# A change to a kernel

A Trainium2 kernel in raw Bass. Each change is traced through the code before it is run; then its result is given, and at the end why.

## The inputs

From the reference program:

~~~python
kernel_name = 'mk_flamingo_gated_d4_seqx_r8_9ae807'
~~~

The reference program's inputs, by name, type and shape:

~~~text
x: float32 [64, 64, 128]
ctx_768: float32 [64, 64, 96]
mask_BxS_bf1: bool [64, 64]
mask_BxS2_bf1: bool [64, 64]
g_xattn: float32 [4]
g_ffn: float32 [4]
L0_xattn_Wq: float32 [128, 1024]
L0_xattn_Wk: float32 [96, 1024]
L0_xattn_Wv: float32 [96, 1024]
L0_xattn_Wo: float32 [1024, 128]
L0_xattn_bo: float32 [128]
L0_ffn_Wg: float32 [128, 8]
L0_ffn_bg: float32 [8]
L0_ffn_W1: float32 [8, 128, 128]
L0_ffn_b1: float32 [8, 128]
L0_ffn_W2: float32 [8, 128, 128]
L0_ffn_b2: float32 [8, 128]
L1_xattn_Wq: float32 [128, 128]
L1_xattn_Wk: float32 [96, 128]
L1_xattn_Wv: float32 [96, 128]
L1_xattn_W_film_in: float32 [128, 256]
L1_xattn_b_film_in: float32 [256]
L1_xattn_W_film_out: float32 [128, 256]
L1_xattn_b_film_out: float32 [256]
L1_xattn_g_norm_in: float32 [128]
L1_xattn_b_norm_in: float32 [128]
L1_xattn_g_norm_out: float32 [128]
L1_xattn_b_norm_out: float32 [128]
L1_xattn_g_ffn: float32 [128]
L1_xattn_b_ffn: float32 [128]
L1_xattn_W1: float32 [128, 512]
L1_xattn_b1: float32 [512]
L1_xattn_W2: float32 [512, 128]
L1_xattn_b2: float32 [128]
L1_xattn_log_dt: float32 [128]
L1_xattn_A_re: float32 [128, 64]
L1_xattn_A_im: float32 [128, 64]
L1_xattn_C_re: float32 [128, 64]
L1_xattn_C_im: float32 [128, 64]
L1_xattn_D_skip: float32 [128]
L1_xattn_mod_gate: float32 []
L1_ffn_W1: float32 [128, 512]
L1_ffn_b1: float32 [512]
L1_ffn_W2: float32 [512, 128]
L1_ffn_b2: float32 [128]
L1_ffn_ln_gamma: float32 [128]
L1_ffn_ln_beta: float32 [128]
L1_ffn_Wr: float32 [128, 8]
L1_ffn_br: float32 [8]
L2_xattn_Wq: float32 [128, 512]
L2_xattn_Wk: float32 [96, 512]
L2_xattn_Wv: float32 [96, 512]
L2_xattn_Wout: float32 [512, 128]
L2_xattn_bout: float32 [128]
L2_ffn_w_gate: float32 [512, 128]
L2_ffn_w_up: float32 [512, 128]
L2_ffn_w_down: float32 [128, 512]
L3_xattn_Wq: float32 [128, 512]
L3_xattn_Wk: float32 [96, 512]
L3_xattn_Wv: float32 [96, 512]
L3_xattn_Wo: float32 [512, 128]
L3_xattn_bo: float32 [128]
L3_ffn_fast_b: float32 [16, 16]
L3_ffn_w_fc: float32 [512, 128]
L3_ffn_w_proj: float32 [128, 512]
L3_ffn_u: float32 [512, 16]
L3_ffn_v: float32 [16, 128]
L3_ffn_gate: float32 []
~~~

## The kernel

This version passes the check below. Parts that the changes do not touch are left out, as marked.

~~~python
from contextlib import ExitStack
import concourse.bass as bass
from concourse import mybir
ALU = mybir.AluOpType
ACT = mybir.ActivationFunctionType
AX = mybir.AxisListType
F32 = mybir.dt.float32
BF16 = mybir.dt.bfloat16
I32 = mybir.dt.int32
U8 = mybir.dt.uint8
P = 128
B, SEQ, D = 64, 64, 128
CTX, DC = 64, 96
TOK = B * SEQ
TILES = TOK // P
# ... lines 16 to 23 left out
        self.sem, self.base, self.end = sem, base, base + (total or 1)
    def at(self, count):
        return self.base + (max(count, 0) if isinstance(count, int) else count)
# ... lines 27 to 34 left out
        sem, base = self.spare.pop(0) if total and self.spare else (self.new(name), 0)
# ... lines 36 to 70 left out
def allocate(nc, ctx):
# ... lines 72 to 75 left out
    k.sem = k.semaphores.take
    k.ps = ctx.enter_context(nc.psum_tensor("ps", [P, 8, BANK], F32))
    k.x = k.sb("x_res", [P, TILES, D])
    k.ctxT = k.sb("ctxT", [P, TOK])
    k.ident = k.sb("ident", [P, P])
# ... lines 81 to 99 left out
        self.space, self.at, self.size = space, start, space.shape[1]
# ... lines 101 to 117 left out
def setup(k, io):
# ... lines 119 to 126 left out
    HALF, XA = TILES // 2, 8
# ... lines 128 to 139 left out
    def pool(e):
        nc.gpsimd.memset(k.ident[:], 0.0).then_inc(zero.sem, 1)
        e.wait_ge(zero.sem, zero.at(1))
        nc.gpsimd.affine_select(out=k.ident[:], in_=k.ident[:], compare_op=ALU.not_equal, fill=1.0, base=0,
# ... lines 144 to 154 left out
    def turn(n, bank):
        for j in range(4):
            last = nc.tensor.transpose(k.ps[0:DC, bank, j * P:(j + 1) * P], ctx_tok[:, 4 * n + j, :], k.ident[:])
        last.then_inc(turned.sem, 1)
    def lay(e, n, bank):
        e.wait_ge(turned.sem, turned.at(n + 1))
        nc.scalar.copy(k.ctxT[0:DC, n * BANK:(n + 1) * BANK], k.ps[0:DC, bank, :]).then_inc(laid.sem, 1)
# ... lines 162 to 192 left out
def attention_heads(k, io, weights, gate, rounds, ssm, late, route):
    nc = k.nc
    HEADS, DH, C = 16, 64, 8
    INNER = HEADS * DH
    SCALE = DH ** -0.5
    sem = lambda n, total=TILES: k.sem("a0_" + n, total)
# ... lines 199 to 225 left out
    ps = k.ps
# ... lines 227 to 247 left out
    def xn_turn(e, t, s):
        e.wait_ge(xn_done.sem, xn_done.at(t + 1))
        e.wait_ge(rounds.read.sem, rounds.read.at(t - 1))
        nc.tensor.transpose(ps[:, 3, 0:P], k.xn[:, s, 0, :], k.ident[:]).then_inc(xt_full.sem, 1)
# ... lines 252 to 300 left out
    def pe_step(e, t, s):
# ... lines 302 to 336 left out
        for c in range(C):
            last = nc.tensor.transpose(ps[:, 6 + c // 4, c % 4 * P:(c % 4 + 1) * P], PR[:, c, :, :], k.ident[:])
# ... lines 339 to 349 left out
    def keys_copy(e, t):
        for n in range(2):
            e.wait_ge(k_full.sem, k_full.at(2 * t + n + 1))
            nc.scalar.copy(KT[:, 4 * n:4 * n + 4, :], ps[:, n, :].rearrange("p (c j) -> p c j", c=4)).then_inc(k_laid.sem, 1)
    def xn_copy(e, t, s):
        e.wait_ge(xt_full.sem, xt_full.at(t + 1))
        nc.scalar.copy(k.xnT[:, s, 0:P], ps[:, 3, 0:P]).then_inc(xt_laid.sem, 1)
    def queries_copy(e, t):
        for n in range(2):
            e.wait_ge(q_full.sem, q_full.at(2 * t + n + 1))
            nc.scalar.copy(QT[:, 4 * n:4 * n + 4, :], ps[:, 2 + n, :].rearrange("p (c j) -> p c j", c=4)).then_inc(q_laid.sem, 1)
    def heads_copy(e, t):
        e.wait_ge(o_full.sem, o_full.at(t + 1))
        nc.scalar.copy(OT.rearrange("p b c q -> p b (c q)"), ps[:, 0:2, :]).then_inc(o_laid.sem, 1)
# ... lines 364 to 370 left out
    def act_step(e, t, s):
# ... lines 372 to 379 left out
        nc.scalar.copy(V.rearrange("p b c d -> p b (c d)"), ps[:, 6:8, :]).then_inc(v_laid.sem, 1)
# ... lines 381 to 405 left out
        nc.scalar.copy(two_banks(PT.rearrange("p c q -> p (c q)")), ps[:, 6:8, :]).then_inc(p_laid.sem, 1)
# ... lines 407 to 557 left out
def experts(k, io, name, top1, gate, loads, freed, weights, work, prepare=None, aside=None):
    nc = k.nc
    E, C = (8, 1) if top1 else (2, 4)
# ... lines 561 to 563 left out
    sem = lambda n, total=GROUPS: k.sem(f"{name}_{n}", total)
# ... lines 565 to 570 left out
    wt_full, wt_laid, b_full, x_done = sem("weightsT"), sem("weightsT_laid"), sem("bias_full"), sem("x_done")
# ... lines 572 to 591 left out
    ps = k.ps
    before = k.x_ready
# ... lines 594 to 606 left out
    def turn_x(e, n):
# ... lines 608 to 611 left out
        for j in range(GT):
            last = nc.tensor.transpose(ps[:, 5, j * P:(j + 1) * P], k.xn[:, 0, j, :], k.ident[:])
        last.then_inc(xt_full.sem, 1)
    def turn_router_in(e, n):
        e.wait_ge(ln2.out.sem, ln2.out.at(n + 1))
        e.wait_ge(xt_laid.sem, xt_laid.at(n + 1))
        for j in range(GT):
            last = nc.tensor.transpose(ps[:, 5, j * P:(j + 1) * P], k.xn[:, 1, j, :], k.ident[:])
# ... lines 620 to 627 left out
    def turn_logits(e, n):
        for j in range(GT):
            last = nc.tensor.transpose(ps[:, 6, j * NR:(j + 1) * NR], lT[0:NR, j * P:(j + 1) * P], k.ident[0:NR, 0:NR])
# ... lines 631 to 646 left out
    def bias_term(e, g):
        e.wait_ge(r_w.sem, r_w.at(g + 1))
        e.wait_ge(x_done.sem, x_done.at(g))
        for j in range(GT):
            last = nc.tensor.transpose(ps[0:E, 7, j * P:(j + 1) * P], wgt[:, j, :], k.ident[:])
        last.then_inc(wt_full.sem, 1)
    def bias_term2(e, g):
# ... lines 654 to 656 left out
        last.then_inc(b_full.sem, 1)
# ... lines 658 to 687 left out
    def act(e):
# ... lines 689 to 691 left out
        def copy_x(n):
            e.wait_ge(xt_full.sem, xt_full.at(n + 1))
            nc.scalar.copy(xnT, ps[:, 5, :]).then_inc(xt_laid.sem, 1)
# ... lines 695 to 704 left out
        def body(g, more):
            for u in range(U):
# ... lines 707 to 709 left out
                if u == 5:
                    e.wait_ge(wt_full.sem, wt_full.at(g + 1))
                    nc.scalar.copy(wT[0:E, :], ps[0:E, 7, :]).then_inc(wt_laid.sem, 1)
# ... lines 713 to 721 left out
    def dve(e):
# ... lines 723 to 777 left out
        def body(g, more):
# ... lines 779 to 796 left out
            e.wait_ge(b_full.sem, b_full.at(g + 1))
# ... lines 798 to 817 left out
class RoutedExperts:
    E, NR = 8, 8
    PARTS = 2
    HALF = TILES // PARTS
    BLOCKS = HALF + 8
    CHUNKS = BLOCKS // GT
    RING = 3
    def __init__(self, k, io):
        self.k, self.io, nc = k, io, k.nc
        self.spent = []
        def sem(n, total=None):
            taken = k.sem("f0_" + n, None)
            if total:
                self.spent.append((taken.sem, total))
                taken.end = total
            return taken
        T, C, H = TILES, self.PARTS * self.CHUNKS, self.PARTS
        self.zeroed, self.made = sem("zeroed", 1), sem("constants", 4)
        self.w_in, self.cleared = sem("w_loaded"), sem("rows_cleared")
        self.st_done, self.mv_done, self.ve_done, self.rs_done, self.xn_done = (sem("ln_" + n, T) for n in ("stats", "mv", "veps", "rstd", "xn"))
        self.xn_kept, self.xt_full, self.xt_laid = sem("xn_kept", T), sem("xnT_full", T), sem("xnT_laid", T)
        self.l_full, self.l_laid = sem("logits", T), sem("logits_laid", T)
# ... lines 840 to 850 left out
        self.wt_full, self.wt_laid, self.b_full, self.b_added = (sem(n, GROUPS) for n in ("weightsT", "weightsT_laid", "bias_full", "bias_added"))
        self.x_done = sem("x_done", T)
        self.n = 0
        E, H, K = self.E, self.HALF, self.BLOCKS
# ... lines 855 to 864 left out
        cv.at = 27200
# ... lines 866 to 964 left out
    def pool_constants(self, e, half):
        G, E = self.k.nc.gpsimd, self.E
# ... lines 967 to 1009 left out
    def pe_turn(self, e, u, s, place):
# ... lines 1011 to 1014 left out
        k.nc.tensor.transpose(place, self.xn[:, s, :], k.ident[:]).then_inc(self.xt_full.sem, 1)
    def act_turn(self, e, u, s, place):
        e.wait_ge(self.xt_full.sem, u + 1)
        self.k.nc.scalar.copy(self.xT[:, s, :], place).then_inc(self.xt_laid.sem, 1)
    def act_keep(self, e, u, s):
        e.wait_ge(self.xn_done.sem, u + 1)
        e.nop(nofuse=True)
        self.k.nc.scalar.copy(self.xn_all[:, u, :], self.xn[:, s, :]).then_inc(self.xn_kept.sem, 1)
# ... lines 1023 to 1025 left out
    def act_logits(self, e, u, place):
        e.wait_ge(self.l_full.sem, u + 1)
        e.nop(nofuse=True)
        self.k.nc.scalar.copy(self.logit[:, u, :], place).then_inc(self.l_laid.sem, 1)
# ... lines 1030 to 1046 left out
    def pe_rank(self, e, p, place):
        T, H, E = self.k.nc.tensor, self.HALF, self.E
        e.wait_ge(self.picked.sem, p + 1)
        T.matmul(place, self.ahead, self.oh[:, p, :, :].rearrange("p t e -> p (t e)"), start=True, stop=False, skip_group_check=True)
        for t in range(H):
            last = T.matmul(place[:, E * (t + 1):E * (H + 1)], self.every,
                            self.oh[:, p, t, :].unsqueeze(1).to_broadcast([P, H - t, E]), start=False, stop=(t == H - 1), skip_group_check=True)
        last.then_inc(self.ranked.sem, 1)
    def act_rank(self, e, p, place):
        e.wait_ge(self.ranked.sem, p + 1)
        self.k.nc.scalar.copy(self.counts[:, p, :, :].rearrange("p t e -> p (t e)"), place).then_inc(self.rank_laid.sem, 1)
# ... lines 1058 to 1116 left out
    def pe_chunks(self, e, p):
        T, ps, k = self.k.nc.tensor, self.k.ps, self.k
        def turn(c):
# ... lines 1120 to 1125 left out
            for j in range(GT):
                last = T.transpose(ps[:, n % 2, j * P:(j + 1) * P], self.rows_of(n)[:, j, :], k.ident[:])
            last.then_inc(self.st_full.sem, 1)
        def hidden(c):
# ... lines 1130 to 1133 left out
            for j in range(GT):
                last = T.matmul(ps[:, 2 + n % 2, j * P:(j + 1) * P], self.weights_of(n)[:, j, 0:D], self.rT[:, n % 2, j * P:(j + 1) * P],
                                start=True, stop=True)
            last.then_inc(self.h_full.sem, 1)
        def outputs(c):
# ... lines 1139 to 1141 left out
            for j in range(GT):
                last = T.matmul(ps[:, 4 + n % 2, j * P:(j + 1) * P], self.hT[:, n % 2, j * P:(j + 1) * P], self.weights_of(n)[:, j, D:2 * D],
# ... lines 1144 to 1153 left out
    def pe_bias(self, e, g):
        T, ps, k = self.k.nc.tensor, self.k.ps, self.k
        e.wait_ge(self.weighted.sem, GT * g // self.HALF + 1)
        e.wait_ge(self.wt_laid.sem, g)
        for j in range(GT):
            last = T.transpose(ps[0:self.E, 6, j * P:(j + 1) * P], self.wgt[:, GT * g + j, :], k.ident[:])
# ... lines 1160 to 1162 left out
        for j in range(GT):
            last = T.matmul(ps[:, 7, j * P:(j + 1) * P], self.wT[0:self.E, j * P:(j + 1) * P], self.b2[0:self.E, :], start=True, stop=True)
        last.then_inc(self.b_full.sem, 1)
    def pe(self, e):
        k, ps = self.k, self.k.ps
# ... lines 1168 to 1176 left out
    def act_chunks(self, e, p):
        S, ps = self.k.nc.scalar, self.k.ps
        def lay(c):
# ... lines 1180 to 1182 left out
            S.copy(self.rT[:, n % 2, :], ps[:, n % 2, :]).then_inc(self.sx_laid.sem, 1)
        def keep(c):
# ... lines 1185 to 1188 left out
            S.copy(self.out[:, n % 2, :, :].rearrange("p j d -> p (j d)"), ps[:, 4 + n % 2, :]).then_inc(self.o_laid.sem, 1)
# ... lines 1190 to 1205 left out
    def act_bias(self, e, g):
        e.wait_ge(self.wt_full.sem, g + 1)
        e.wait_ge(self.b_full.sem, g)
        self.k.nc.scalar.copy(self.wT[0:self.E, :], self.k.ps[0:self.E, 6, :]).then_inc(self.wt_laid.sem, 1)
    def act(self, e):
        k, ps = self.k, self.k.ps
# ... lines 1212 to 1215 left out
        k.nc.scalar.copy(self.logit[:, self.LAST:TILES, :].rearrange("p t e -> p (t e)"), ps[:, 0, 0:4 * self.E]).then_inc(self.l_laid.sem, 4)
# ... lines 1217 to 1221 left out
    def dve_bias(self, e, g):
        k = self.k
        e.wait_ge(self.b_full.sem, g + 1)
# ... lines 1225 to 1263 left out
        sem = lambda n: k.sem("ssm_" + n)
# ... lines 1265 to 1369 left out
        G, before, z2 = self.k.nc.gpsimd, self.Z[:, bass.ts(t - 1, 2), :, :], self.z2
# ... lines 1371 to 1398 left out
def attention_ssm(k, io, freed, route):
    nc = k.nc
    H, DH, KTOP, GATE, HID = 4, 32, 32, 1, 4
    SCALE = float(DH) ** -0.5
    MASKED, TAKEN = -1e38, -3e38
    sem = lambda n, total=TILES: k.sem("a1_" + n, total)
    io1 = {n[len("L1_xattn_"):]: v for n, v in io.items() if n.startswith("L1_xattn_")}
    before = k.x_ready
    ps = k.ps
    cv = Carve(k.arena)
    U = cv.f32(TILES, D)
    XS = cv.f32(TILES, D)
    FO = cv.f32(TILES, 2 * D)
    wq, wk, wv = cv.f32(P), cv.f32(P), cv.f32(P)
    wf = cv.f32(4 * D)
    wfraw = cv.f32(4 * D)
    bf = cv.f32(4 * D)
    w1 = cv.f32(HID * P)
    w2 = cv.f32(HID, D)
    rows = cv.f32(5, D)
    cols = cv.f32(2 + HID)
    mg = cv.f32(1)
    head_of = cv.f32(H)
    first_row = k.ssm.t2[:].rearrange("p a c n -> p (a c n)")[:, 0:P]
    mb = cv.f32(TILES, CTX)
    tmask = cv.f32(TILES)
    start_rings = cv.at
    mask8 = cv.f32(TILES * CTX // 4).bitcast(U8)
    tm8 = cv.f32(P // 4).bitcast(U8)
    tmf = cv.f32(P)
    cv.at = start_rings
    qT = cv.f32(2, P)
    kbd = cv.f32(2, 2, H, CTX)
    W = cv.f32(2, H, CTX)
    W2 = cv.f32(2, H, CTX)
    EX = cv.f32(2, H, CTX)
    m8 = cv.f32(4, H, 8)
    nm, sums, rec = cv.f32(2, H), cv.f32(2, H), cv.f32(2, H)
    vs = cv.f32(2, 2, D)
    aT = cv.f32(2, P)
    cT = cv.f32(2, P)
    F = cv.f32(2, 2 * D)
    cg = cv.f32(2, P)
    cv2 = Carve(k.arena, start_rings)
    hin = cv2.f32(GT * P)
    hT = cv2.f32(2, GT * P)
    w_in, w2_in, prep = sem("w_loaded", None), sem("masks_loaded", None), sem("prepared", 7)
    prep_p, prep_t, prep_tt = sem("prepared_pool", 1), sem("text_mask_turned", 1), sem("text_mask_laid", 1)
    ln_sems = [sem("ln_" + n) for n in ("stats", "mv", "veps", "rstd", "out")]
    ln_stats_done, ln_mv_done, _, ln_rstd_done, ln_out_done = ln_sems
    b_step, b_rstd, b_out = sem("ln2_step", 3 * TILES), sem("ln2_rstd"), sem("ln2_out")
    u_kept, c_laid = sem("u_kept"), sem("ctx_tile")
    xt_full, xt_laid, q_full, q_laid, k_full, k_laid = (sem(n) for n in ("xT_full", "xT_laid", "q_full", "q_laid", "k_full", "k_laid"))
    s_full, s_laid, s_masked, v_full, v_laid = (sem(n) for n in ("scores", "scores_laid", "masked", "v_full", "v_laid"))
    tk = sem("top", 16 * TILES)
    e_done, sel_done, n_step, a_done = sem("exp"), sem("selected"), sem("norm_step", 2 * TILES), sem("attn")
# ... lines 1455 to 1461 stand in the diff
    hid_full, hid_laid = sem("hid_full", HID * GROUPS), sem("hid_laid", HID * GROUPS)
    ht_full, ht_laid, o_full, o_added = (sem(n, GROUPS) for n in ("hinT_full", "hinT_laid", "ffn_full", "ffn_added"))
    z_step, x_done = sem("z_step", 2 * GROUPS), sem("x_done", GROUPS)
    k.x_ready = x_done
    lnC = GroupNorm(k, "a1_lnC", 0, lambda g, j: XS[:, 4 * g + j, :], lambda g, j: k.xn[:, 0, j, :])
    lnD = GroupNorm(k, "a1_lnD", 1, lambda g, j: XS[:, 4 * g + j, :], lambda g, j: XS[:, 4 * g + j, :])
    def flat(v):
        return v.rearrange("p h j -> p (h j)")
    def more(t, ahead):
        return not isinstance(t, int) or t + ahead < TILES
    loads = [
        (wq, io1["Wq"]), (wk[0:DC, :], io1["Wk"]), (wv[0:DC, :], io1["Wv"]),
        (wfraw[:, 0:2 * D], io1["W_film_in"]), (wfraw[:, 2 * D:], io1["W_film_out"]),
        (bf[0:1, 0:2 * D], io1["b_film_in"].rearrange("(a n) -> a n", a=1)),
        (bf[0:1, 2 * D:], io1["b_film_out"].rearrange("(a n) -> a n", a=1)),
        (w1, io1["W1"]), (w2, io1["W2"].rearrange("(c p) d -> p c d", p=P)),
        (rows[:, 0, :], io1["g_norm_in"].rearrange("(a n) -> a n", a=1).partition_broadcast(P)),
        (rows[:, 1, :], io1["b_norm_in"].rearrange("(a n) -> a n", a=1).partition_broadcast(P)),
        (rows[:, 2, :], io1["g_norm_out"].rearrange("(a n) -> a n", a=1).partition_broadcast(P)),
        (rows[:, 3, :], io1["b_norm_out"].rearrange("(a n) -> a n", a=1).partition_broadcast(P)),
        (rows[0:1, 4, :], io1["b2"].rearrange("(a n) -> a n", a=1)),
        (cols[:, 0:1], io1["g_ffn"].rearrange("(p a) -> p a", a=1)),
        (cols[:, 1:2], io1["b_ffn"].rearrange("(p a) -> p a", a=1)),
        (cols[:, 2:2 + HID], io1["b1"].rearrange("(c p) -> p c", p=P)),
        (mg, io1["mod_gate"].rearrange("(a n) -> a n", a=1).partition_broadcast(P)),
    ]
    READY = 16 * len(loads)
    ctx_mask = io["mask_BxS2_bf1"].rearrange("(t b) j -> b t j", b=2)
    masks = [(mask8[b * SEQ:(b + 1) * SEQ, :].rearrange("p (t j) -> p t j", j=CTX), ctx_mask[b:b + 1].partition_broadcast(SEQ)) for b in range(2)]
    masks.append((tm8[0:TILES, :], io["mask_BxS_bf1"].rearrange("b s -> (b s)").rearrange("(t p) -> t p", p=P)))
    def sp(e):
        e.wait_ge(freed.sem, freed.end)
        with nc.allow_non_contiguous_dma(reason="per-channel columns are small"):
            for dst, src in loads:
                e.dma_start(dst, src).then_inc(w_in.sem, 16)
            for dst, src in masks:
                if len(src.shape) == 4:
                    src = src.rearrange("p a t j -> p (a t) j")
                e.dma_start(dst, src).then_inc(w2_in.sem, 16)
    def ctx_copy(t, s):
        nc.gpsimd.tensor_copy(cg[:, s, :], k.ctxT[:, bass.ts(t, P)]).then_inc(c_laid.sem, 1)
    def rstd(e, ln, t, s, slot):
        e.wait_ge(ln[1].sem, ln[1].at(t + 1))
        nc.gpsimd.tensor_tensor(k.veps[:, slot, s:s + 1], k.mv[:, slot, s, 1:2], k.eps[:, 0:1], ALU.add).then_inc(ln[2].sem, 1)
        e.wait_ge(ln[2].sem, ln[2].at(t + 1))
        nc.gpsimd.tensor_tensor(k.rstd[:, slot, s:s + 1], k.veps[:, slot, s:s + 1], k.half[:, 0:1], ALU.pow).then_inc(ln[3].sem, 1)
    def modulate(e, t, s):
        e.wait_ge(f_laid.sem, f_laid.at(t + 1))
        e.nop(nofuse=True)
        nc.gpsimd.tensor_tensor(XS[:, t, :], XS[:, t, :], F[:, s, 0:D], ALU.mult).then_inc(xs_step.sem, 1)
        e.wait_ge(xs_step.sem, xs_step.at(t + 1))
        e.nop(nofuse=True)
        nc.gpsimd.tensor_tensor(XS[:, t, :], XS[:, t, :], F[:, s, D:2 * D], ALU.add).then_inc(xs_done.sem, 1)
# ... lines 1515 to 1528 left out
    def norm_in(e, t):
        e.wait_ge(b_out.sem, b_out.at(t + 1))
        e.nop(nofuse=True)
        nc.gpsimd.tensor_tensor(XS[:, t, :], XS[:, t, :], rows[:, 0, :], ALU.mult).then_inc(l2_step.sem, 1)
        e.wait_ge(l2_step.sem, l2_step.at(2 * t + 1))
        e.nop(nofuse=True)
        nc.gpsimd.tensor_tensor(XS[:, t, :], XS[:, t, :], rows[:, 1, :], ALU.add).then_inc(l2_step.sem, 1)
# ... lines 1536 to 1538 left out
        e.nop(nofuse=True)
        nc.gpsimd.tensor_tensor(W[:, s, :, :], W[:, s, :, :], mb[:, t, :].unsqueeze(1).to_broadcast([P, H, CTX]), ALU.add).then_inc(s_masked.sem, 1)
    def pool_step(e, t, s):
        o = 1 - s
        if more(t, 1):
            mask_scores(e, t + 1, o)
        if more(t, 2):
            keep_u(e, t + 2, s)
        if more(t, 2):
            norm_in(e, t + 2)
        if more(t, 2):
            e.wait_ge(v_full.sem, v_full.at(t + 1))
            e.nop(nofuse=True)
            ctx_copy(t + 2, s)
        if more(t, 4):
            rstd(e, ln_sems, t + 4, s, 0)
            e.wait_ge(b_out.sem, b_out.at(t + 3))
            rstd_u(e, t + 4, s)
        if not (isinstance(t, int) and t == 0):
            modulate(e, t - 1, o)
        if isinstance(t, int) and t < 8:
            route.pool_pair(e, t)
    def tail_sum(e, engine, g, step, done, n):
        yg = XS[:, bass.ts(g, GT), :]
        fo = FO[:, bass.ts(g, GT), :]
        engine.tensor_tensor(yg, yg, fo[:, :, 0:D], ALU.mult).then_inc(step.sem, 1)
        e.wait_ge(step.sem, step.at(2 * n + 1))
        e.nop(nofuse=True)
        engine.tensor_tensor(yg, yg, fo[:, :, D:2 * D], ALU.add).then_inc(step.sem, 1)
        e.wait_ge(step.sem, step.at(2 * n + 2))
        e.nop(nofuse=True)
        engine.tensor_tensor(yg, yg, U[:, bass.ts(g, GT), :], ALU.add).then_inc(done.sem, 1)
    def pool(e):
        e.wait_ge(route.o_full.sem, route.PARTS * route.CHUNKS)
        e.wait_ge(prep_p.sem, prep_p.at(1))
        e.wait_ge(prep_tt.sem, prep_tt.at(1))
        e.wait_ge(w_in.sem, w_in.at(READY))
        for t in range(2):
            ctx_copy(t, t)
        for t in range(2):
            rstd(e, ln_sems, t, t, 0)
            rstd_u(e, t, t)
        for t in range(2):
            keep_u(e, t, t)
        for t in (2, 3):
            rstd(e, ln_sems, t, t % 2, 0)
            e.wait_ge(b_out.sem, b_out.at(t - 1))
            rstd_u(e, t, t % 2)
        norm_in(e, 0)
        norm_in(e, 1)
        mask_scores(e, 0, 0)
        late_tiles(e, lambda t, s: pool_step(e, t, s))
# ... lines 1591 to 1597 stand in the diff
        lnC.pool_rstd(e, 0)
        lnC.pool_rstd(e, 1)
        pool_sum(2)
        def body(g, _):
            if group_ahead(g, 2):
                lnC.pool_rstd(e, g + 2)
            if group_ahead(g, 3):
                pool_sum(g + 3)
            lnD.pool_rstd(e, g)
        pipelined_groups(e, body, tail=3)
    def dve_prep(e):
        e.wait_ge(w_in.sem, w_in.at(READY))
        e.wait_ge(w2_in.sem, w2_in.at(48))
        V = nc.vector
        V.tensor_scalar(mb.rearrange("p t j -> p (t j)"), mask8, -1.0, -MASKED, ALU.add, ALU.mult).then_inc(prep_p.sem, 1)
        V.memset(wk[DC:P, :], 0.0)
        V.memset(wv[DC:P, :], 0.0)
        V.memset(first_row, 0.0)
        V.memset(head_of[:], 0.0).then_inc(prep.sem, 1)
        e.wait_ge(prep.sem, prep.at(1))
        for h in range(H):
            V.memset(head_of[h * DH:(h + 1) * DH, h:h + 1], 1.0)
        V.memset(first_row[0:1, :], 1.0)
        V.tensor_scalar(wf, wfraw, mg, None, ALU.mult).then_inc(prep.sem, 1)
        V.tensor_scalar(bf[0:1, :], bf[0:1, :], mg[0:1, :], None, ALU.mult).then_inc(prep.sem, 1)
        V.tensor_scalar(rows[:, 2:4, :], rows[:, 2:4, :], k.gates[:, GATE:GATE + 1], None, ALU.mult).then_inc(prep.sem, 1)
        V.tensor_scalar(tmf[0:TILES, :], tm8[0:TILES, :], 1.0 / H, None, ALU.mult).then_inc(prep.sem, 1)
        e.wait_ge(prep.sem, prep.at(5))
        bfv = bf[0:1, :].rearrange("p (a b d) -> p a b d", a=2, b=2)
        V.tensor_scalar(bfv[:, :, 0, :], bfv[:, :, 0, :], 1.0, None, ALU.add).then_inc(prep.sem, 1)
        e.wait_ge(prep.sem, prep.at(6))
        V.tensor_copy(wfraw[0:1, :], bf[0:1, :]).then_inc(prep.sem, 1)
        e.wait_ge(prep_t.sem, prep_t.at(1))
        V.tensor_copy(tmask, ps[:, 0, 0:TILES]).then_inc(prep_tt.sem, 1)
        e.wait_ge(prep.sem, prep.at(7))
        e.wait_ge(prep_p.sem, prep_p.at(1))
    def topk_round(e, t, s, r):
        V = nc.vector
        src = W if r == 0 else W2
        before_round = 16 * t + 4 * r
        for half in range(2):
            if r > 0:
                e.wait_ge(tk.sem, tk.at(before_round - 1 + half))
                e.nop(nofuse=True)
            for h in (2 * half, 2 * half + 1):
                ins = V.max(m8[:, r, h, :], src[:, s, h, :])
            ins.then_inc(tk.sem, 1)
        for half in range(2):
            e.wait_ge(tk.sem, tk.at(before_round + 1 + half))
            e.nop(nofuse=True)
            for h in (2 * half, 2 * half + 1):
                ins = V.match_replace(W2[:, s, h, :], m8[:, r, h, :], src[:, s, h, :], TAKEN)
# ... lines 1650 to 1661 left out
        e.wait_ge(ln_stats_done.sem, ln_stats_done.at(t + 1))
        e.nop(nofuse=True)
        nc.vector.bn_aggr(k.mv[:, 0, s, :], k.stat[:, 0, s, :]).then_inc(ln_mv_done.sem, 1)
    def dve_step(e, t, s):
        V = nc.vector
        o = 1 - s
        if isinstance(t, int) and 2 <= t < 10:
            route.dve_pair(e, t - 2)
        if isinstance(t, int) and t == 10:
            e.wait_ge(before.sem, before.end)
        e.wait_ge(s_masked.sem, s_masked.at(t + 1))
        e.nop(nofuse=True)
        topk_round(e, t, s, 0)
        if more(t, 4):
            stats_a(e, t + 4, s)
        topk_round(e, t, s, 1)
        if more(t, 3):
            e.wait_ge(u_kept.sem, u_kept.at(t + 2))
            e.nop(nofuse=True)
            e.wait_ge(xt_full.sem, xt_full.at(t + 2))
            e.wait_ge(b_out.sem, b_out.at(t + 2))
            norm_a(e, t + 3, o)
        topk_round(e, t, s, 2)
        if more(t, 4):
            aggregate_a(e, t + 4, s)
        topk_round(e, t, s, 3)
        e.wait_ge(e_done.sem, e_done.at(t + 1))
        e.wait_ge(tk.sem, tk.at(16 * t + 16))
        V.scalar_tensor_tensor(flat(EX[:, s, :, :]), flat(W2[:, s, :, :]), TAKEN, flat(EX[:, s, :, :]), ALU.is_equal, ALU.mult).then_inc(sel_done.sem, 1)
        e.wait_ge(sel_done.sem, sel_done.at(t + 1))
        V.tensor_reduce(sums[:, s, :], EX[:, s, :, :], AX.X, ALU.add).then_inc(n_step.sem, 1)
        e.wait_ge(n_step.sem, n_step.at(2 * t + 1))
        V.reciprocal(rec[:, s, :], sums[:, s, :]).then_inc(n_step.sem, 1)
    def dve(e):
        V = nc.vector
        dve_prep(e)
        e.wait_ge(before.sem, route.HALF)
        for t in range(4):
            s = t % 2
            stats_a(e, t, s)
            if t > 1:
                e.wait_ge(b_rstd.sem, b_rstd.at(t - 1))
            aggregate_a(e, t, s)
            if t == 2:
                e.wait_ge(b_out.sem, b_out.at(1))
                e.wait_ge(u_kept.sem, u_kept.at(1))
                e.wait_ge(xt_full.sem, xt_full.at(1))
            if t < 3:
                norm_a(e, t, s)
                e.wait_ge(ln_out_done.sem, ln_out_done.at(t + 1))
        late_tiles(e, lambda t, s: dve_step(e, t, s))
        k.perturb(e)
# ... lines 1714 to 1720 stand in the diff
        for g in range(2):
            if g == 0:
                e.wait_ge(y0_done.sem, y0_done.at(1))
            else:
                e.wait_ge(y_done.sem, y_done.at(1))
            lnC.dve_stats(g)
            lnC.dve_aggregate(e, g, False)
            e.wait_ge(ht_full.sem, ht_full.at(g))
            lnC.dve_apply(e, g, g)
        def add_to_x(g):
            yg, xg = XS[:, bass.ts(g, GT), :], k.x[:, bass.ts(g, GT), :]
            e.wait_ge(lnD.out.sem, lnD.out.at(g + 1))
            e.nop(nofuse=True)
            V.tensor_tensor(yg, yg, rows[:, 2, :].unsqueeze(1).to_broadcast([P, GT, D]), ALU.mult).then_inc(z_step.sem, 1)
            e.wait_ge(z_step.sem, z_step.at(2 * g + 1))
            e.nop(nofuse=True)
            V.tensor_tensor(yg, yg, rows[:, 3, :].unsqueeze(1).to_broadcast([P, GT, D]), ALU.add).then_inc(z_step.sem, 1)
            e.wait_ge(z_step.sem, z_step.at(2 * g + 2))
            e.nop(nofuse=True)
            V.tensor_tensor(xg, xg, yg, ALU.add).then_inc(x_done.sem, 1)
        def body(g, _):
            ahead = group_ahead(g, 2)
            if ahead:
                e.wait_ge(y_done.sem, y_done.at(g + 2))
                e.nop(nofuse=True)
                lnC.dve_stats(g + 2)
                e.wait_ge(lnC.stats.sem, lnC.stats.at(g + 3))
                e.nop(nofuse=True)
                lnC.dve_aggregate(e, g + 2, True)
            e.wait_ge(o_full.sem, o_full.at(g + 1))
            yg = XS[:, bass.ts(g, GT), :]
            V.tensor_tensor(yg, ps[:, 3, :].rearrange("p (j d) -> p j d", j=GT), yg, ALU.add).then_inc(o_added.sem, 1)
            if ahead:
                e.wait_ge(ht_full.sem, ht_full.at(g + 2))
                lnC.dve_apply(e, g + 2, g + 2)
            e.wait_ge(o_added.sem, o_added.at(g + 1))
            e.nop(nofuse=True)
            lnD.dve_stats(g)
            e.wait_ge(lnD.stats.sem, lnD.stats.at(g + 1))
            e.nop(nofuse=True)
            lnD.dve_aggregate(e, g, True)
            if not (isinstance(g, int) and g == 0):
                add_to_x(g - 1)
            lnD.dve_apply(e, g, g)
        pipelined_groups(e, body, tail=3)
        add_to_x(GROUPS - 1)
    def act_keys(e, t, s):
        e.wait_ge(k_full.sem, k_full.at(t + 1))
        for h in range(H):
            last = nc.scalar.activation(kbd[:, s, :, h, :], ps[:, 2, 0:P].rearrange("p (b j) -> p b j", b=2), ACT.Copy,
                                        scale=head_of[:, h:h + 1])
        last.then_inc(k_laid.sem, 1)
    def act_query(e, t, s):
        e.wait_ge(q_full.sem, q_full.at(t + 1))
        nc.scalar.copy(qT[:, s, :], ps[:, 1, 0:P]).then_inc(q_laid.sem, 1)
    def act_norm_u(e, t, s):
# ... lines 1777 to 1779 left out
        nc.scalar.activation(XS[:, t, :], k.xn[:, s, 0, :], ACT.Copy, scale=k.rstd[:, 1, s:s + 1]).then_inc(b_out.sem, 1)
# ... lines 1781 to 1787 left out
    def act_scores(e, t, s):
# ... lines 1789 to 1791 left out
        nc.scalar.copy(flat(W[:, s, :, :]), ps[:, 3, 0:H * CTX]).then_inc(s_laid.sem, 1)
    def act_step(e, t, s):
# ... lines 1794 to 1797 left out
        e.wait_ge(v_full.sem, v_full.at(t + 1))
        nc.scalar.copy(vs[0:CTX, s, :, :].rearrange("p b d -> p (b d)"), ps[0:CTX, 4, 0:2 * D]).then_inc(v_laid.sem, 1)
        if film:
            act_scale(e, t - 1, o)
        if more(t, 2):
            e.wait_ge(xt_full.sem, xt_full.at(t + 3))
            nc.scalar.copy(k.xnT[:, s, 0:P], ps[:, 0, 0:P]).then_inc(xt_laid.sem, 1)
            act_keys(e, t + 2, s)
        if film:
            e.wait_ge(a_full.sem, a_full.at(t))
            nc.scalar.copy(aT[0:CTX, o, :], ps[0:CTX, 5, 0:P]).then_inc(a_laid.sem, 1)
        e.wait_ge(nm_done.sem, nm_done.at(t + 1))
        for h in range(H):
            last = nc.scalar.activation(EX[:, s, h, :], W[:, s, h, :], ACT.Exp, bias=nm[:, s, h:h + 1], scale=SCALE)
        last.then_inc(e_done.sem, 1)
        if film:
            e.wait_ge(c_full.sem, c_full.at(t))
            nc.scalar.copy(cT[:, o, :], ps[:, 6, 0:P]).then_inc(cT_laid.sem, 1)
        if more(t, 2):
            act_query(e, t + 2, s)
        if more(t, 3):
            act_norm_u(e, t + 3, o)
        if film:
            act_film(e, t - 1, o)
    def act_film(e, t, s):
        e.wait_ge(xs_done.sem, xs_done.at(t))
        e.wait_ge(f_full.sem, f_full.at(t + 1))
        e.nop(nofuse=True)
        nc.scalar.copy(F[:, s, :], ps[:, 7, 0:2 * D])
        nc.scalar.copy(FO[:, t, :], ps[:, 7, 2 * D:4 * D]).then_inc(f_laid.sem, 1)
    def act_last_film(e, t, s):
        act_scale(e, t, s)
        e.wait_ge(a_full.sem, a_full.at(t + 1))
        nc.scalar.copy(aT[0:CTX, s, :], ps[0:CTX, 5, 0:P]).then_inc(a_laid.sem, 1)
        e.wait_ge(c_full.sem, c_full.at(t + 1))
        nc.scalar.copy(cT[:, s, :], ps[:, 6, 0:P]).then_inc(cT_laid.sem, 1)
        act_film(e, t, s)
    def act(e):
        for c in range(2):
            e.wait_ge(route.stored[c].sem, 16 * route.CHUNKS)
        e.wait_ge(w_in.sem, w_in.at(READY))
        e.wait_ge(prep_p.sem, prep_p.at(1))
        e.wait_ge(prep_tt.sem, prep_tt.at(1))
        for t in range(2):
            act_norm_u(e, t, t)
            e.wait_ge(xt_full.sem, xt_full.at(t + 1))
            nc.scalar.copy(k.xnT[:, t, 0:P], ps[:, 0, 0:P]).then_inc(xt_laid.sem, 1)
            act_keys(e, t, t)
            act_query(e, t, t)
        act_norm_u(e, 2, 0)
        act_scores(e, 0, 0)
        pipelined_tiles(e, lambda t, s: act_step(e, t, s), tail=4)
# ... lines 1850 to 1857 stand in the diff
        turn_copy(0)
        def body(g, more_):
            for c in range(HID):
                e.wait_ge(hid_full.sem, hid_full.at(HID * g + c + 1))
                nc.scalar.activation(hT[:, c % 2, :], ps[:, 1 + c % 2, :], ACT.Gelu, bias=cols[:, 2 + c:3 + c]).then_inc(hid_laid.sem, 1)
            if more_:
                turn_copy(g + 1)
        pipelined_groups(e, body)
    T = nc.tensor
    def pe_turn(e, t, s):
        e.wait_ge(ln_out_done.sem, ln_out_done.at(t + 1))
        e.wait_ge(xt_laid.sem, xt_laid.at(t))
        T.transpose(ps[:, 0, 0:P], k.xn[:, s, 0, :], k.ident[:]).then_inc(xt_full.sem, 1)
    def pe_keys(e, t, s):
        e.wait_ge(k_laid.sem, k_laid.at(t))
        e.nop(nofuse=True)
        T.matmul(ps[:, 2, 0:P], wk, k.ctxT[:, bass.ts(t, P)], start=True, stop=True).then_inc(k_full.sem, 1)
    def pe_query(e, t, s):
        e.wait_ge(xt_laid.sem, xt_laid.at(t + 1))
        e.wait_ge(q_laid.sem, q_laid.at(t))
        T.matmul(ps[:, 1, 0:P], wq, k.xnT[:, s, 0:P], start=True, stop=True).then_inc(q_full.sem, 1)
    def pe_scores(e, t, s):
        e.wait_ge(q_laid.sem, q_laid.at(t + 1))
        e.wait_ge(k_laid.sem, k_laid.at(t + 1))
        e.wait_ge(s_laid.sem, s_laid.at(t))
        e.nop(nofuse=True)
        for b in range(2):
            last = T.matmul(ps[64 * b:64 * b + 64, 3, 0:H * CTX], qT[:, s, 64 * b:64 * b + 64], flat(kbd[:, s, b, :, :]), start=True, stop=True)
        last.then_inc(s_full.sem, 1)
    def pe_attn(e, t, s):
        e.wait_ge(a_done.sem, a_done.at(t + 1))
        e.wait_ge(a_laid.sem, a_laid.at(t))
        for h in range(H):
            last = T.matmul(ps[0:CTX, 5, 0:P], EX[:, s, h, :], k.ident[:], start=(h == 0), stop=(h == H - 1))
        last.then_inc(a_full.sem, 1)
    def pe_context(e, t, s):
        e.wait_ge(cT_laid.sem, cT_laid.at(t))
        e.wait_ge(a_laid.sem, a_laid.at(t + 1))
        e.nop(nofuse=True)
        for b in range(2):
            last = T.matmul(ps[:, 6, b * SEQ:(b + 1) * SEQ], vs[0:CTX, s, b, :], aT[0:CTX, s, b * SEQ:(b + 1) * SEQ], start=True, stop=True)
        last.then_inc(c_full.sem, 1)
    def pe_film_bias(e, t):
        e.wait_ge(f_laid.sem, f_laid.at(t))
        T.matmul(ps[:, 7, :], first_row, wfraw, start=True, stop=False)
    def pe_film(e, t, s):
        e.wait_ge(cT_laid.sem, cT_laid.at(t + 1))
        T.matmul(ps[:, 7, :], cT[:, s, :], wf, start=False, stop=True).then_inc(f_full.sem, 1)
    def pe_step(e, t, s):
        o = 1 - s
        film = not (isinstance(t, int) and t == 0)
        if more(t, 1):
            pe_scores(e, t + 1, o)
        e.wait_ge(c_laid.sem, c_laid.at(t + 1))
        e.wait_ge(v_laid.sem, v_laid.at(t))
        e.nop(nofuse=True)
        for b in range(2):
            last = T.matmul(ps[0:CTX, 4, b * D:(b + 1) * D], cg[:, s, b * CTX:(b + 1) * CTX], wv, start=True, stop=True)
        last.then_inc(v_full.sem, 1)
        if more(t, 2):
            pe_turn(e, t + 2, s)
            pe_keys(e, t + 2, s)
        if film:
            pe_film_bias(e, t - 1)
            pe_attn(e, t - 1, o)
            pe_context(e, t - 1, o)
        if more(t, 2):
            pe_query(e, t + 2, s)
        if film:
            pe_film(e, t - 1, o)
    def pe(e):
        e.wait_ge(w2_in.sem, w2_in.at(48))
        e.wait_ge(prep.sem, prep.at(5))
        T.transpose(ps[:, 0, 0:TILES], tmf[0:TILES, :], k.ident[0:TILES, 0:TILES]).then_inc(prep_t.sem, 1)
        e.wait_ge(prep.sem, prep.at(7))
        e.wait_ge(prep_p.sem, prep_p.at(1))
        e.wait_ge(prep_tt.sem, prep_tt.at(1))
        e.wait_ge(w_in.sem, w_in.at(READY))
        for t in range(2):
            pe_turn(e, t, t)
            pe_keys(e, t, t)
            pe_query(e, t, t)
        pe_scores(e, 0, 0)
        pipelined_tiles(e, lambda t, s: pe_step(e, t, s), tail=4)
        pe_film_bias(e, TILES - 1)
        pe_attn(e, TILES - 1, 1)
        pe_context(e, TILES - 1, 1)
        pe_film(e, TILES - 1, 1)
        for n in range(2):
            T.matmul(ps[:, 0, :], k.ident[:], wf, start=True, stop=True)
        e.wait_ge(f_laid.sem, f_laid.at(TILES))
        e.wait_ge(xs_done.sem, xs_done.at(TILES))
        e.wait_ge(k.ssm.toep_in.sem, 32)
        for q in range(0, 8, 2):
            for flip in range(2):
                for i in range(16):
                    for b in range(2):
                        bank = q + (b ^ flip)
                        d = 16 * bank + i
# ... lines 1957 to 1963 stand in the diff
                last = T.transpose(ps[:, 0, j * P:(j + 1) * P], k.xn[:, 0, j, :], k.ident[:])
            last.then_inc(ht_full.sem, 1)
        turn(0)
        def hidden(g, c):
            if c == 0:
                e.wait_ge(ht_laid.sem, ht_laid.at(g + 1))
            T.matmul(ps[:, 1 + c % 2, :], w1[:, c * P:(c + 1) * P], hin, start=True, stop=True).then_inc(hid_full.sem, 1)
        def outputs(g, c):
            e.wait_ge(hid_laid.sem, hid_laid.at(HID * g + c + 1))
            if c == 0:
                e.wait_ge(o_added.sem, o_added.at(g))
            for j in range(GT):
                T.matmul(ps[:, 3, j * P:(j + 1) * P], hT[:, c % 2, j * P:(j + 1) * P], w2[:, c, :],
                         start=(c == 0 and j == 0), stop=False, skip_group_check=True)
        def body(g, more_):
            hidden(g, 0)
            hidden(g, 1)
            outputs(g, 0)
            hidden(g, 2)
            outputs(g, 1)
            hidden(g, 3)
            if more_:
                turn(g + 1)
            outputs(g, 2)
            outputs(g, 3)
            for j in range(GT):
                last = T.matmul(ps[:, 3, j * P:(j + 1) * P], k.ones, rows[0:1, 4, :], start=False, stop=(j == GT - 1), skip_group_check=True)
            last.then_inc(o_full.sem, 1)
        pipelined_groups(e, body)
    return dict(sp=sp, pe=pe, act=act, dve=dve, pool=pool)
class Thresholds:
    BITS = 31
    def __init__(self, k, io):
        self.k, self.io = k, io
        sem = lambda n: k.sem("thr_" + n)
        self.w_in, self.ready, self.counted, self.total, self.read, self.step = (sem(n) for n in ("loaded", "ready", "counted", "totals", "totals_read", "step"))
        self.abs = k.sb("thr_abs", [P, 1024 + 8])
        self.hits = k.sb("thr_hits", [P, 2, 1024 + 8], BF16)
        self.need = k.sb("thr_need", [P, 8])
        self.count = k.sb("thr_count", [P, 8])
        self.cur = k.sb("thr_found", [P, 8], I32)
        self.cand = k.sb("thr_candidate", [P, 8], I32)
        self.bit = k.sb("thr_bit", [P, 8], I32)
        self.enough = k.sb("thr_enough", [P, 8], I32)
        self.sets = [(0, 512, P * 512), (512, 512, P * 512), (1024, 4, P * 4), (1028, 1, P)]
    def sp(self, e):
        io, a = self.io, self.abs
        with self.k.nc.allow_non_contiguous_dma(reason="biases are small"):
            e.dma_start(a[:, 0:512], io["L1_ffn_W1"]).then_inc(self.w_in.sem, 16)
            e.dma_start(a[:, 512:1024].rearrange("p (c d) -> p c d", c=4), io["L1_ffn_W2"].rearrange("(c p) d -> p c d", p=P)).then_inc(self.w_in.sem, 16)
            e.dma_start(a[:, 1024:1028], io["L1_ffn_b1"].rearrange("(c p) -> p c", p=P)).then_inc(self.w_in.sem, 16)
            e.dma_start(a[:, 1028:1029], io["L1_ffn_b2"].rearrange("(p a) -> p a", a=1)).then_inc(self.w_in.sem, 16)
    def dve_start(self, e):
# ... lines 2017 to 2050 left out
        for i, (at, n, _) in enumerate(self.sets):
# ... lines 2052 to 2065 left out
def ffn1(k, io, freed):
# ... lines 2067 to 2080 left out
    def prepare(k, io, v):
# ... lines 2082 to 2084 left out
        def dve(e):
# ... lines 2086 to 2110 left out
            perturb(v.b2[0:2, :], v.b2[0:2, :], a2[0:2, 0:D], 3, slice(0, 2), k.ident[0:2, 1:2])
# ... lines 2112 to 2136 left out
def decoder(k, io, weights, freed):
    nc, ps = k.nc, k.ps
# ... lines 2139 to 2144 left out
    HID = IC * P
# ... lines 2146 to 2149 left out
    before = k.x_ready
    sem = lambda n, total: k.sem("dec_" + n, total)
# ... lines 2152 to 2188 left out
    wf, wp, tf, tp = cv.f32(IC, D), cv.f32(HID), cv.f32(IC, D), cv.f32(HID)
# ... lines 2190 to 2224 left out
    def sp(e):
# ... lines 2226 to 2229 left out
        with nc.allow_non_contiguous_dma(reason="a 16 by 16 matrix, transposed"):
            for dst, src in (
                (wf, io["L3_ffn_w_fc"].rearrange("(c p) d -> p c d", p=P)), (wp, io["L3_ffn_w_proj"]),
# ... lines 2233 to 2242 left out
    def turn_xn(e, t, s):
        e.wait_ge(xn_done.sem, xn_done.at(t + 1))
        T_.transpose(ps[:, 1, 256:256 + P], xn[:, s, :], k.ident[:]).then_inc(xt_full.sem, 1)
# ... lines 2246 to 2264 left out
    def pe_weights(e, r):
# ... lines 2266 to 2274 left out
        if r == 5:
            e.wait_ge(w3_in.sem, w3_in.at(96))
            e.wait_ge(w2_laid.sem, w2_laid.at(3))
            for c in range(IC):
                last = T_.transpose(ps[0:R, 6, c * P:(c + 1) * P], un[:, c, :], k.ident[:])
# ... lines 2280 to 2285 left out
        if r == 8:
            e.wait_ge(w3_ready.sem, w3_ready.at(1))
            for i in range(2):
                for c in range(IC):
                    last = T_.transpose(ps[:, 6 + i, c * P:(c + 1) * P], tf[:, c, :] if i == 0 else tp[:, c * P:(c + 1) * P], k.ident[:])
# ... lines 2291 to 2300 left out
    def pe_step(e, t, r, b):
# ... lines 2302 to 2357 left out
        if turns_x(r):
# ... lines 2359 to 2361 left out
            for j in range(GT):
                last = T_.transpose(ps[:, 0, j * P:(j + 1) * P], k.xn[:, 0, j, :], k.ident[:])
            last.then_inc(x3_full.sem, 1)
        pe_weights(e, r)
        if 1 <= r < STEPS + 1:
# ... lines 2367 to 2369 left out
            for c in range(C):
                last = T_.transpose(ps[:, 2, c * P:(c + 1) * P], PR[:, o, c, :, :], k.ident[:])
# ... lines 2372 to 2414 left out
    def copy_xn(e, t, s):
        e.wait_ge(xt_full.sem, xt_full.at(t + 1))
        S.copy(xnT[:, s * P:(s + 1) * P], ps[:, 1, 256:256 + P]).then_inc(xt_laid.sem, 1)
    def copy_queries(e, t):
        e.wait_ge(q_full.sem, q_full.at(t + 1))
        S.copy(QT.rearrange("p c q -> p (c q)"), ps[:, 1, :]).then_inc(q_laid.sem, 1)
    def copy_keys(e, t):
        e.wait_ge(k_full.sem, k_full.at(t + 1))
        S.copy(KT.rearrange("p c q -> p (c q)"), ps[:, 0, :]).then_inc(k_laid.sem, 1)
    def copy_heads(e, t):
        e.wait_ge(o_full.sem, o_full.at(t - 1))
        S.copy(OT.rearrange("p b c q -> p b (c q)"), ps[:, 1:3, 0:256]).then_inc(o_laid.sem, 1)
    def copy_values(e, t, s):
        e.wait_ge(v_full.sem, v_full.at(t + 1))
        S.copy(VH[:, s, :, :, :].rearrange("p b c d -> p (b c d)"), ps[:, 5, :]).then_inc(v_laid.sem, 1)
# ... lines 2430 to 2435 left out
    def act_weights(e, r):
        if r == 4:
            e.wait_ge(w2_turned.sem, w2_turned.at(3))
            for i in range(3):
                S.copy(wT[:, i, :], bank16(6 + i % 2)[:, 512 * (i // 2):512 * (i // 2) + HID]).then_inc(w2_laid.sem, 1)
    def act_step(e, t, r, b):
# ... lines 2442 to 2468 left out
        if downs(r):
            e.wait_ge(ht_full.sem, ht_full.at(t - F2))
            S.copy(hT[:], bank16(0)[:, 0:HID]).then_inc(ht_laid.sem, 1)
        if turns_q(r):
            S.copy(qT[:], bank16(0)[:, 512:512 + GT * P]).then_inc(qt_laid.sem, 1)
        if turns_x(r):
            e.wait_ge(x3_full.sem, x3_full.at(b - 9))
            S.copy(x3T, ps[:, 0, :]).then_inc(x3_laid.sem, 1)
        act_weights(e, r)
        if 1 <= r < STEPS + 1:
            e.wait_ge(p_full.sem, p_full.at(t))
            S.copy(PT.rearrange("p c q -> p (c q)"), ps[:, 2, :]).then_inc(p_laid.sem, 1)
# ... lines 2481 to 2567 left out
    def dve_weights(e, r):
        if r == 0:
# ... lines 2570 to 2573 left out
            V.tensor_copy(identb[:], k.ident[:]).then_inc(w2_sum.sem, 1)
# ... lines 2575 to 2588 left out
        if r == 4:
            e.wait_ge(w3_in.sem, w3_in.at(96))
            V.tensor_reduce(s5[:, 0:IC], wf[:], AX.X, ALU.add, apply_absolute_value=True)
# ... lines 2592 to 2597 left out
        if r == 5:
            e.wait_ge(w3_step.sem, w3_step.at(3))
            for c in range(IC):
                V.tensor_scalar(tf[:, c, :], wf[:, c, :], i5[:, c:c + 1], ROUND, ALU.mult, ALU.add)
# ... lines 2602 to 2820 left out
~~~

## The check

Each version is built for the chip and then run in the instruction-level simulator with its race detector on. The run must end, and the outputs must be finite and agree with the reference within bounds. A version can fail by a data race, a semaphore race, a deadlock, NaN or inf, wrong values, a read of memory that it has not written, or a refusal by the build. The simulator fills memory that was never written with NaN and refuses most reads of bytes that still belong to an earlier tile.

## Change 1, to the kernel above

~~~diff
--- before.py
+++ after.py
@@ -1455,7 +1455,7 @@
     r_done = sem("recip_masked")
     a_full, a_laid, c_full, cT_laid, f_full, f_laid = (sem(n) for n in ("attnT_full", "attnT_laid", "cT_full", "cT_laid", "film_full", "film_laid"))
     xs_step, xs_done = sem("xs_step"), sem("xs_done")
-    b_full, b_laid = sem("conv_full", 8), sem("conv_laid", 8)
+    b_full, b_laid, b_last = sem("conv_full", 8), sem("conv_laid", 7), sem("conv_last_laid", 1)
     k.conv_done = b_full
     y_step, y_done = sem("y_step", 2 * GROUPS - 2), sem("y_done", GROUPS - 1)
     y0_step, y0_done = sem("y0_step", 2), sem("y0_done", 1)
@@ -1591,7 +1591,8 @@
         modulate(e, TILES - 1, 1)
         def pool_sum(g):
             tail_sum(e, nc.gpsimd, g, y_step, y_done, g - 1)
-        e.wait_ge(b_laid.sem, b_laid.at(8))
+        e.wait_ge(b_laid.sem, b_laid.at(7))
+        e.wait_ge(b_last.sem, b_last.at(1))
         e.wait_ge(f_laid.sem, f_laid.at(TILES))
         e.wait_ge(u_kept.sem, u_kept.at(TILES))
         pool_sum(1)
@@ -1714,7 +1715,8 @@
         for q in range(7):
             e.wait_ge(b_full.sem, b_full.at(q // 2 * 2 + 2))
             V.tensor_copy(XS[:, :, 16 * q:16 * q + 16], ps[:, q, :].rearrange("p (d t) -> p t d", t=TILES)).then_inc(b_laid.sem, 1)
-        e.wait_ge(b_laid.sem, b_laid.at(8))
+        e.wait_ge(b_laid.sem, b_laid.at(7))
+        e.wait_ge(b_last.sem, b_last.at(1))
         e.wait_ge(f_laid.sem, f_laid.at(TILES))
         e.wait_ge(u_kept.sem, u_kept.at(TILES))
         tail_sum(e, V, 0, y0_step, y0_done, 0)
@@ -1850,8 +1852,9 @@
         act_last_film(e, TILES - 1, 1)
         nc.scalar.activation(k.preload[:], k.half[:, 0:1], ACT.Gelu)
         e.wait_ge(b_full.sem, b_full.at(8))
-        nc.scalar.copy(XS[:, :, 112:128], ps[:, 7, :].rearrange("p (d t) -> p t d", t=TILES)).then_inc(b_laid.sem, 1)
-        e.wait_ge(b_laid.sem, b_laid.at(8))
+        nc.scalar.copy(XS[:, :, 112:128], ps[:, 7, :].rearrange("p (d t) -> p t d", t=TILES)).then_inc(b_last.sem, 1)
+        e.wait_ge(b_laid.sem, b_laid.at(7))
+        e.wait_ge(b_last.sem, b_last.at(1))
         def turn_copy(n):
             e.wait_ge(ht_full.sem, ht_full.at(n + 1))
             nc.scalar.activation(hin, ps[:, 0, :], ACT.Identity, bias=cols[:, 1:2], scale=cols[:, 0:1]).then_inc(ht_laid.sem, 1)
@@ -1957,7 +1960,11 @@
                         half = slice(b * SEQ, (b + 1) * SEQ)
                         last = T.matmul(ps[half, bank, i * TILES:(i + 1) * TILES], k.toep[half, d, :], XS[half, :, d], start=True, stop=True)
             last.then_inc(b_full.sem, 2)
-        e.wait_ge(b_laid.sem, b_laid.at(8))
+        e.wait_ge(b_laid.sem, b_laid.at(2))
+        for n in range(7):
+            T.matmul(ps[:, 0, :], k.ident[:], wf, start=True, stop=True)
+        e.wait_ge(b_laid.sem, b_laid.at(7))
+        e.wait_ge(b_last.sem, b_last.at(1))
         def turn(n):
             e.wait_ge(lnC.out.sem, lnC.out.at(n + 1))
             for j in range(GT):
~~~

### Trace

1. The hunks in order.
- Semaphores: `b_laid` shrinks from 8 to 7 counts; `b_last` is taken with total 1, named "a1_conv_last_laid".
- `pool`: the wait for `b_laid.at(8)` becomes `b_laid.at(7)` plus `b_last.at(1)`, ahead of `pool_sum(1)`.
- `dve`: the same split, ahead of `tail_sum(e, V, 0, ...)`.
- `act`: the copy from bank 7 into `XS[:, :, 112:128]` now increments `b_last`; the same two waits follow it.
- `pe`: the single wait becomes `b_laid.at(2)`, seven matmuls from `k.ident` and `wf` into `ps[:, 0, :]`, then both full waits before `turn`.

2. Count the increments. The DVE loop `for q in range(7)` adds one to `b_laid` per trip: q=0 gives base+1, q=3 gives base+4, q=6 gives base+7. ACT adds one to `b_last`. Declared totals are 7 and 1, so `end` is right for each. No printed increment or wait still uses `b_laid.at(8)`: the four old waits (pool, dve, act, pe) are all replaced.

3. Can `b_laid.at(2)` be met by the wrong increments? Under the old scheme ACT's bank 7 copy also raised `b_laid`, so a value of 2 could have meant bank 0 plus bank 7. Now only DVE raises it. The copies all run on one queue; the Trainium skill's PSUM page calls the VectorE queue strict FIFO, and each increment is attached to its own copy, so it fires on completion. The second increment belongs to q=1 and the first to q=0. Even with the count ambiguous within DVE, two of seven in FIFO order are q=0 and q=1. The wait has one meaning.

4. Run the bank 0 accesses. Conv matmuls for q=0 write banks 0 and 1, then `last.then_inc(b_full.sem, 2)`. DVE waits `b_full.at(q // 2 * 2 + 2)`, which is 2 for q=0 and 1, then reads `ps[:, 0, :]` and `ps[:, 1, :]`. PE issues all conv rounds to q=6 and then reaches `b_laid.at(2)`. By then DVE has finished with bank 0. The warm-up output is `ps[:, 0, :]`, 512 fp32, 2 KiB, bank 0 alone.

5. Do the other readers collide with it? While the seven matmuls run, DVE reads banks 2 to 6 and ACT reads bank 7. Those are different banks, so no bank conflict arises. No conv result still needed lies in bank 0, because q=0 has already gone into `XS[:, :, 0:16]`. Does ACT read bank 0 in this stretch? Its first read is `turn_copy(0)`, behind `ht_full.at(1)`, which PE raises only after the transposes of `turn(0)`.

6. After the warm-up, `turn(0)` writes bank 0 by PE transposes. The PSUM page states that matmuls start and complete in program order, so the last warm-up write lands first. Each warm-up has `start=True, stop=True`, and transposes do not accumulate onto it. Bank 3 is the only accumulation bank later in this stage, and it opens with `start=(c == 0 and j == 0)`; bank 0's bits do not reach it.

7. Operands: `k.ident[:]` is [128, 128] fp32 and `wf` is `cv.f32(4 * D)`, 512 columns in fp32. The identical call already stands before the conv, in `for n in range(2)`. The output fits one bank and both inputs are in SBUF on all partitions, so the form is legal. Values are finite: `wf` is `wfraw` times `mg`, written in `dve_prep` under `prep`, whose value 7 PE waited for.

8. The lifetime of `wf` now extends. Its last reads used to be the pre-conv warm-ups; now it is read after all conv rounds. Who could write those bytes meanwhile? Within this stage, `cv2 = Carve(k.arena, start_rings)` puts `hin` and `hT` at `start_rings`, and `wf` was carved earlier, below it. So ACT's `hin` write does not touch it. `U`, `XS` and `FO` are separate carvings too.

9. Could the next stage overwrite `wf` on `k.conv_done = b_full`? That handle signals the end of the conv, and PE reads `wf` after raising it. Its users are in lines left out. The printed arena around `wf` still has live neighbours at this time: `w1`, `w2`, `rows`, `cols` and `FO` are read through the tail. Nothing printed writes `wf` after `dve_prep`. `k.perturb(e)` is called by DVE before the bank copies with no printed ordering on the last film; its body is also left out. This point stays open, without a printed line that breaks it.

10. Deadlock check. PE waits for DVE's q=0 and q=1 copies, which need `b_full` at 2, already raised. Then it waits for 7 and `b_last`. DVE needs `b_full` 4, 6, 8, all raised before PE stops. ACT needs `b_full.at(8)`, raised too. The ACT wait for `b_laid.at(7)` follows its own `b_last` increment, and DVE's wait for `b_last` follows its seven copies. No cycle forms.

11. Is any consumer weaker ordered than before? `pool_sum(1)`, `tail_sum` of group 0 on DVE, ACT's `turn_copy` and PE's `turn` each wait for both counters. Together they mean all eight copies, the same condition as the old 8. The `XS` column ranges 0:112 and 112:128 are thus complete before in-place use.

12. Semaphore supply: `self.spare.pop(0) if total and self.spare else (self.new(name), 0)` takes a spare or a new one. One more request shifts later assignments. The rules that fill `spare` are left out; the base and `end` arithmetic uses the true totals, 7 and 1. Whether the limit is near cannot be summed from the printed lines.

13. Weighing: no printed fault. The riskiest new access is the early write of bank 0, closed by `e.wait_ge(b_laid.sem, b_laid.at(2))` now that DVE alone raises `b_laid`. The remaining doubts are the longer life of `wf` past `conv_done` and the shifted semaphore supply. The forecast is that the version passes.

Verdict before the run: it passes the check (chance of passing: 86 in 100).

### Result

The version passed the check. It also gave the right result on a Trainium2 chip.

## Why change 1 passed

A near version failed with a semaphore race:

~~~text
SemaphoreRace: Activation (I-9529) increments semaphore 222:a1_conv_laid from 7 to 8 and is not ordered after PE (I-4298)'s wait for it >= 2, which can be met by DVE (I-13545) (incremented it to 1), DVE (I-13547) (incremented it to 2) and also by DVE (I-13545) (incremented it to 1) and this update: on hardware the wait may pass after either.
~~~

From that version to this one:

~~~diff
--- before.py
+++ after.py
@@ -1456,5 +1456,5 @@
     a_full, a_laid, c_full, cT_laid, f_full, f_laid = (sem(n) for n in ("attnT_full", "attnT_laid", "cT_full", "cT_laid", "film_full", "film_laid"))
     xs_step, xs_done = sem("xs_step"), sem("xs_done")
-    b_full, b_laid = sem("conv_full", 8), sem("conv_laid", 8)
+    b_full, b_laid, b_last = sem("conv_full", 8), sem("conv_laid", 7), sem("conv_last_laid", 1)
     k.conv_done = b_full
     y_step, y_done = sem("y_step", 2 * GROUPS - 2), sem("y_done", GROUPS - 1)
@@ -1592,5 +1592,6 @@
         def pool_sum(g):
             tail_sum(e, nc.gpsimd, g, y_step, y_done, g - 1)
-        e.wait_ge(b_laid.sem, b_laid.at(8))
+        e.wait_ge(b_laid.sem, b_laid.at(7))
+        e.wait_ge(b_last.sem, b_last.at(1))
         e.wait_ge(f_laid.sem, f_laid.at(TILES))
         e.wait_ge(u_kept.sem, u_kept.at(TILES))
@@ -1715,5 +1716,6 @@
             e.wait_ge(b_full.sem, b_full.at(q // 2 * 2 + 2))
             V.tensor_copy(XS[:, :, 16 * q:16 * q + 16], ps[:, q, :].rearrange("p (d t) -> p t d", t=TILES)).then_inc(b_laid.sem, 1)
-        e.wait_ge(b_laid.sem, b_laid.at(8))
+        e.wait_ge(b_laid.sem, b_laid.at(7))
+        e.wait_ge(b_last.sem, b_last.at(1))
         e.wait_ge(f_laid.sem, f_laid.at(TILES))
         e.wait_ge(u_kept.sem, u_kept.at(TILES))
@@ -1851,6 +1853,7 @@
         nc.scalar.activation(k.preload[:], k.half[:, 0:1], ACT.Gelu)
         e.wait_ge(b_full.sem, b_full.at(8))
-        nc.scalar.copy(XS[:, :, 112:128], ps[:, 7, :].rearrange("p (d t) -> p t d", t=TILES)).then_inc(b_laid.sem, 1)
-        e.wait_ge(b_laid.sem, b_laid.at(8))
+        nc.scalar.copy(XS[:, :, 112:128], ps[:, 7, :].rearrange("p (d t) -> p t d", t=TILES)).then_inc(b_last.sem, 1)
+        e.wait_ge(b_laid.sem, b_laid.at(7))
+        e.wait_ge(b_last.sem, b_last.at(1))
         def turn_copy(n):
             e.wait_ge(ht_full.sem, ht_full.at(n + 1))
@@ -1961,5 +1964,6 @@
         for n in range(7):
             T.matmul(ps[:, 0, :], k.ident[:], wf, start=True, stop=True)
-        e.wait_ge(b_laid.sem, b_laid.at(8))
+        e.wait_ge(b_laid.sem, b_laid.at(7))
+        e.wait_ge(b_last.sem, b_last.at(1))
         def turn(n):
             e.wait_ge(lnC.out.sem, lnC.out.at(n + 1))
~~~

The easiest place to break is PE's new early wait, `e.wait_ge(b_laid.sem, b_laid.at(2))`, which lets seven warm-up matmuls overwrite bank 0. In the near version ACT's bank 7 copy also raised `b_laid`. ACT waits only for `b_full.at(8)`, and PE has raised that before it reaches the early wait. ACT's increment is therefore ordered neither after the wait nor after DVE's first two increments. Value 2 can be DVE's first two copies, or DVE's first copy and ACT's. That is the message: "increments semaphore 222:a1_conv_laid from 7 to 8 and is not ordered after PE (I-4298)'s wait for it >= 2". The rule, that different increments must not be able to meet one wait, comes from the message.

Here the copy ends in `.then_inc(b_last.sem, 1)`. Only DVE raises `b_laid`, in queue order, so 2 means q=0 and q=1. DVE then reads banks 2 to 6 and ACT reads bank 7, away from bank 0. Every later user waits for `b_laid.at(7)` and `b_last.at(1)`, which together equal the old 8.

In the near version either pair of increments includes the bank 0 copy, so its race would likely not have damaged bank 0; not run on a chip. The earlier kernel was protected by waiting only for all 8.

The trace in hindsight. The forecast was right. Step 3 decided it: it names the second meaning of value 2 ("bank 0 plus bank 7") and removes it because only DVE raises `b_laid`. Steps 4, 5 and 10 close the bank and deadlock risks. The counts 7, 1, 8 and the bank numbers recount correctly.

Two doubts rested on left-out lines: step 9, on users of `k.conv_done` and the body of `k.perturb(e)`, and step 12, on how `spare` is filled. The pass settles both for the simulated run: `wf` gave no race or wrong value, and the semaphore supply sufficed. The chip run gave the right result too.

To carry over. When a wait on a shared counter is lowered from its full total to a partial count, list every engine that increments it. If an unordered engine's increment can fill in for the one meant, the checker reports a semaphore race even where the bytes at stake are already free.
